# Filler matmuls on the tensor engine through the attention tail, the routing phase and the run-up to the experts

A Trainium2 kernel in raw Bass, reviewed for correctness before it was run.

## The reference

~~~python
import numpy as np
import jax
import jax.numpy as jnp
def _softmax(x, axis=-1):
    return jax.nn.softmax(x, axis=axis)
def _gelu(x):
    return jax.nn.gelu(x, approximate=True)
def _silu(x):
    return jax.nn.silu(x)
def _sigmoid(x):
    return jax.nn.sigmoid(x)
def _layernorm(x, axis=-1, eps=1e-05):
    m = jnp.mean(x, axis=axis, keepdims=True)
    v = jnp.var(x, axis=axis, keepdims=True)
    return (x - m) / jnp.sqrt(v + eps)
def _scatter_add(tgt, idx, src, axis=0):
    return tgt.at[idx].add(src)
def _segment_sum(src, seg, n):
    return jax.ops.segment_sum(src, seg, n)
kernel_name = 'mk_xattn_ffn_d1_seqx_r4_39b0d5'
def setup_inputs(seed: int=0):
    np.random.seed(seed)
    _w = jnp.asarray
    def _rec_inputs():
        import jax
        import jax.numpy as jnp
        _rk = jax.random.key(seed)
        x = -0.0002928 + 1 * jax.random.normal(jax.random.fold_in(_rk, 1), (2, 1024, 256), jnp.float32)
        _lenS = 1024 - jax.random.randint(jax.random.fold_in(_rk, 7), (2,), 0, max(1, 1024 // 4) + 1, jnp.int32)
        _lenS2 = 64 - jax.random.randint(jax.random.fold_in(_rk, 8), (2,), 0, max(1, 64 // 4) + 1, jnp.int32)
        _ctx_1024P = jax.random.normal(jax.random.fold_in(_rk, 11), (2, 16, 256), jnp.float32)
        _ctx_1024c = jax.random.dirichlet(jax.random.fold_in(_rk, 511), 0.3 * jnp.ones((16,), jnp.float32), (2, 64))
        _ctx_1024t = jnp.einsum('bsk,bkd->bsd', _ctx_1024c, _ctx_1024P)
        _ctx_1024t = _ctx_1024t * jax.lax.rsqrt(jnp.mean(jnp.square(_ctx_1024t)) + 1e-12) * 0.953939
        ctx_1024 = -1.39393e-06 + 0.999914 * (_ctx_1024t + 0.3 * jax.random.normal(jax.random.fold_in(_rk, 611), (2, 64, 256), jnp.float32))
        fside_BxS2_0 = jax.random.uniform(jax.random.fold_in(_rk, 12), (2, 64), jnp.float32, 0.0, 9)
        return (x, ctx_1024, fside_BxS2_0)
    x, ctx_1024, fside_BxS2_0 = _rec_inputs()
    def _L0_xattn_setup():
        import jax, jax.numpy as jnp
        import numpy as np
        B, N, E, H = (2, 512, 256, 16)
        HD = E // H
        key = jax.random.key(seed)
        ks = jax.random.split(key, 8)
        query = jax.random.normal(ks[0], (B, N, E), dtype=jnp.float32)
        k_in = jax.random.normal(ks[1], (B, N, E), dtype=jnp.float32)
        v_in = jax.random.normal(ks[2], (B, N, E), dtype=jnp.float32)
        key_abundance = jax.random.randint(ks[3], (B, N), 1, 10).astype(jnp.float32)
        in_proj_weight = jax.random.normal(ks[4], (3 * E, HD * H), dtype=jnp.float32) * (1.0 / np.sqrt(E))
        in_proj_bias = jax.random.normal(ks[5], (3 * HD * H,), dtype=jnp.float32) * 0.02
        out_proj_weight = jax.random.normal(ks[6], (E, HD * H), dtype=jnp.float32) * (1.0 / np.sqrt(E))
        out_proj_bias = jax.random.normal(ks[7], (E,), dtype=jnp.float32) * 0.02
        return {'query': query, 'key': k_in, 'value': v_in, 'key_abundance': key_abundance, 'in_proj_weight': in_proj_weight, 'in_proj_bias': in_proj_bias, 'out_proj_weight': out_proj_weight, 'out_proj_bias': out_proj_bias, 'num_heads': H}
    _L0_xattn_all = _L0_xattn_setup()
    _L0_xattn_in = {k: v for k, v in _L0_xattn_all.items() if k in ('in_proj_weight', 'in_proj_bias', 'out_proj_weight', 'out_proj_bias')}
    del _L0_xattn_all
    def _L0_ffn_setup():
        import jax, jax.numpy as jnp
        import numpy as np
        TOP_K = 2
        NUM_EXPERTS = 8
        DIM = 256
        HIDDEN = 704
        BS, SLEN = (2, 256)
        def _grouped_ffn(x, w1, w2, w3, counts):
            num_experts = w1.shape[0]
            ends = jnp.cumsum(counts)
            starts = ends - counts
            t = jnp.arange(x.shape[0])
            out = jnp.zeros((x.shape[0], w2.shape[-1]), x.dtype)
            for e in range(num_experts):
                m = ((t >= starts[e]) & (t < ends[e])).astype(x.dtype)[:, None]
                xe = x * m
                h = jax.nn.silu(xe @ w1[e]) * (xe @ w3[e])
                out = out + h @ w2[e] * m
            return out
        key = jax.random.key(seed)
        k = jax.random.split(key, 5)
        std = 0.02
        return {'x': jax.random.normal(k[0], (BS, SLEN, DIM), jnp.float32), 'gate_w': jax.random.normal(k[1], (NUM_EXPERTS, DIM), jnp.float32) * std, 'expert_bias': jnp.zeros((NUM_EXPERTS,), jnp.float32), 'w1': jax.random.normal(k[2], (NUM_EXPERTS, DIM, HIDDEN), jnp.float32) * std, 'w2': jax.random.normal(k[3], (NUM_EXPERTS, HIDDEN, DIM), jnp.float32) * std, 'w3': jax.random.normal(k[4], (NUM_EXPERTS, DIM, HIDDEN), jnp.float32) * std}
    _L0_ffn_all = _L0_ffn_setup()
    _L0_ffn_in = {k: v for k, v in _L0_ffn_all.items() if k in ('gate_w', 'expert_bias', 'w1', 'w2', 'w3')}
    del _L0_ffn_all
    return {'x': x, 'ctx_1024': ctx_1024, 'fside_BxS2_0': fside_BxS2_0, 'L0_xattn_in_proj_weight': _L0_xattn_in['in_proj_weight'], 'L0_xattn_in_proj_bias': _L0_xattn_in['in_proj_bias'], 'L0_xattn_out_proj_weight': _L0_xattn_in['out_proj_weight'], 'L0_xattn_out_proj_bias': _L0_xattn_in['out_proj_bias'], 'L0_ffn_gate_w': _L0_ffn_in['gate_w'], 'L0_ffn_expert_bias': _L0_ffn_in['expert_bias'], 'L0_ffn_w1': _L0_ffn_in['w1'], 'L0_ffn_w2': _L0_ffn_in['w2'], 'L0_ffn_w3': _L0_ffn_in['w3']}
def reference(x, ctx_1024, fside_BxS2_0, L0_xattn_in_proj_weight, L0_xattn_in_proj_bias, L0_xattn_out_proj_weight, L0_xattn_out_proj_bias, L0_ffn_gate_w, L0_ffn_expert_bias, L0_ffn_w1, L0_ffn_w2, L0_ffn_w3):
    import jax
    import jax.numpy as jnp
    def _L0_xattn_ref(query, key, value, key_abundance, in_proj_weight, in_proj_bias, out_proj_weight, out_proj_bias, num_heads):
        import jax, jax.numpy as jnp
        import numpy as np
        B, N, E, H = (2, 512, 256, 16)
        HD = E // H
        b, n_q, e = query.shape
        n_k = key.shape[1]
        hd = in_proj_weight.shape[1] // num_heads
        w_q, w_k, w_v = jnp.split(in_proj_weight, 3, axis=0)
        b_q, b_k, b_v = jnp.split(in_proj_bias, 3, axis=0)
        q = query @ w_q.T + b_q
        k = key @ w_k.T + b_k
        v = value @ w_v.T + b_v
        q = q.reshape(b, n_q, num_heads, hd).transpose(0, 2, 1, 3)
        k = k.reshape(b, n_k, num_heads, hd).transpose(0, 2, 1, 3)
        v = v.reshape(b, n_k, num_heads, hd).transpose(0, 2, 1, 3)
        scale = 1.0 / jnp.sqrt(jnp.asarray(hd, dtype=q.dtype))
        scores = jnp.einsum('bhqd,bhkd->bhqk', q, k) * scale
        scores = scores + jnp.log(key_abundance)[:, None, None, :]
        attn = jax.nn.softmax(scores, axis=-1)
        out = jnp.einsum('bhqk,bhkd->bhqd', attn, v)
        out = out.transpose(0, 2, 1, 3).reshape(b, n_q, num_heads * hd)
        return out @ out_proj_weight.T + out_proj_bias
    def _L0_ffn_ref(x, gate_w, expert_bias, w1, w2, w3):
        import jax, jax.numpy as jnp
        import numpy as np
        TOP_K = 2
        NUM_EXPERTS = 8
        DIM = 256
        HIDDEN = 704
        BS, SLEN = (2, 256)
        def _grouped_ffn(x, w1, w2, w3, counts):
            num_experts = w1.shape[0]
            ends = jnp.cumsum(counts)
            starts = ends - counts
            t = jnp.arange(x.shape[0])
            out = jnp.zeros((x.shape[0], w2.shape[-1]), x.dtype)
            for e in range(num_experts):
                m = ((t >= starts[e]) & (t < ends[e])).astype(x.dtype)[:, None]
                xe = x * m
                h = jax.nn.silu(xe @ w1[e]) * (xe @ w3[e])
                out = out + h @ w2[e] * m
            return out
        bs, slen, dim = x.shape
        num_experts = gate_w.shape[0]
        xf = x.reshape(bs * slen, dim)
        scores = jax.nn.softmax((xf @ gate_w.T).astype(jnp.float32), axis=-1)
        _, sel = jax.lax.top_k(scores + expert_bias, TOP_K)
        top_scores = jnp.take_along_axis(scores, sel, axis=1).reshape(-1)
        sel_flat = sel.reshape(-1)
        counts = jnp.zeros((num_experts,), jnp.int32).at[sel_flat].add(1)
        order = jnp.argsort(sel_flat, stable=True)
        top_scores_sorted = top_scores[order]
        token_idx = order // TOP_K
        routed = xf[token_idx] * top_scores_sorted[:, None].astype(xf.dtype)
        routed_out = _grouped_ffn(routed, w1, w2, w3, counts)
        out = jnp.zeros_like(xf).at[token_idx].add(routed_out)
        return out.reshape(bs, slen, dim)
    x = x + _L0_xattn_ref(_layernorm(x, axis=-1), ctx_1024, ctx_1024, fside_BxS2_0, L0_xattn_in_proj_weight, L0_xattn_in_proj_bias, L0_xattn_out_proj_weight, L0_xattn_out_proj_bias, 16)
    x = x + _L0_ffn_ref(_layernorm(x, axis=-1), L0_ffn_gate_w, L0_ffn_expert_bias, L0_ffn_w1, L0_ffn_w2, L0_ffn_w3)
    return x
_drawn_inputs = setup_inputs
def setup_inputs(seed=0):
    import zlib
    import numpy as np
    out = dict(_drawn_inputs(seed))
    spreads = {'L0_ffn_expert_bias': (0.0, 0.8)}
    factors = {'L0_xattn_in_proj_bias': 3.339,
     'L0_xattn_out_proj_bias': 3.192,
     'L0_ffn_gate_w': 8.0,
     'L0_ffn_w1': 8.0,
     'L0_ffn_w2': 8.0,
     'L0_ffn_w3': 8.0}
    for name, (base, spread) in spreads.items():
        noise = np.random.default_rng([zlib.crc32(name.encode()), seed]).standard_normal(out[name].shape)
        drawn = base * np.exp(spread * noise) if base else spread * noise
        out[name] = jnp.asarray(drawn.astype(out[name].dtype))
    for name, factor in factors.items():
        out[name] = (out[name] * factor).astype(out[name].dtype)
    return out
~~~

## The kernel before

This version passed the check below.

Parts that the change does not touch are left out, as marked.

~~~python
from contextlib import ExitStack
import concourse.bass as bass
from concourse import mybir
ALU = mybir.AluOpType
ACT = mybir.ActivationFunctionType
F32 = mybir.dt.float32
F16 = mybir.dt.float16
I32 = mybir.dt.int32
AX = mybir.AxisListType
P = 128
LN_EPS = 1e-5
TINY = 1.2e-38
def xattn_moe(nc, x, ctx_in, abundance, w_in, b_in, w_out, b_out, gate_w, expert_bias, w1, w2, w3, out):
    B, N, D = x.shape
    S2 = ctx_in.shape[1]
    HD = 16
    H = D // HD
    E, _, F = w1.shape
    KD = D // P
    KF = (F + P - 1) // P
    FL = F - (KF - 1) * P
    UT = N // P
    T = B * UT
    TOK = B * N
    SL = H * S2
    HS = SL // 2
    TOPK = 2
    J = (TOK * TOPK + E * (P - 1)) // P
    NOUT = HD + 1
    W13 = KD * F
    W2H = KF // 2 * D
    HALF = W13 + W2H
    WE = 2 * HALF
    FH = F // 2
    XR = D + E
    assert B == 2 and KD == 2 and E == 8 and UT == 8 and KF == 6 and FL == P // 2
    with ExitStack() as stack:
        def sb(name, shape, dt=F32):
            return stack.enter_context(nc.sbuf_tensor(name, shape, dt))
        def sem(name):
            return stack.enter_context(nc.semaphore(name))
        table = nc.dram_tensor("table", [TOK, XR], F32, kind="Internal").ap()
        acc = nc.dram_tensor("acc", [TOK + P, D], F32, kind="Internal").ap()
# ... lines 44 to 47 left out
        ARENA = T * D + B * KD * SL
# ... lines 49 to 61 left out
        kb = take(B * SL, F16).rearrange("p (b c n) -> p b c n", b=B, c=H // 2)
        wq_hi, wq_lo = (take(KD * D, F16).rearrange("p (k n) -> p k n", k=KD) for _ in range(2))
        xT = [take(2 * KD * P, F16).rearrange("p (c t) -> p c t", t=P) for _ in range(2)]
        q16 = [take(SL, F16) for _ in range(2)]
# ... lines 66 to 94 left out
        EARLY = T - 2
        take = Region(arena)
        LC = (KF - 1) * P
# ... lines 98 to 104 left out
        y_sb = [xn2[i][:, :] for i in range(2)]
        score_w = sb("score_w", [P, E])
        slot_score = [sb(f"slot_score{i}", [P, 1]) for i in range(2)]
        get_now = [sb(f"get_now{i}", [P, 1], I32) for i in range(2)]
        put_now = [sb(f"put_now{i}", [P, 1], I32) for i in range(2)]
        ident = sb("ident", [P, P])
        ident16 = sb("ident16", [P, P], F16)
        ones16 = sb("ones16", [P, P], F16)
        shares16 = sb("shares16", [P, P], F16)
        low_rows = sb("low_rows", [P, 1])
        before_half = sb("before_half", [P, P], F16)
        iota_p = sb("iota_p", [P, P])
        tok_id = sb("tok_id", [P, T])
        pad_row = sb("pad_row", [P, 1])
        tie = sb("tie", [P, E, E])
        lower = sb("lower", [P, E, E])
        tile_edge = sb("tile_edge", [P, E, T])
        gateT = sb("gateT", [P, KD, E])
        woT = sb("woT", [P, KD, D])
        v_blk = sb("v_blk", [P, B, 8, 2 * NOUT])
        bo16 = sb("bo16", [P, D], F16)
        ebias = sb("ebias", [P, E])
        take = Region(w_hi[:, 3 * WE:(E - 1) * WE].bitcast(F32))
        prep = take(6 * D).rearrange("p (r d) -> p r d", r=6)
        wo_n = take(2 * D).rearrange("p (r d) -> p r d", r=2)
        ctx_n = take(D)
        wkT = take(KD * D).rearrange("p (k n) -> p k n", k=KD)
        wvT = take(KD * D).rearrange("p (k n) -> p k n", k=KD)
        ctxD = take(KD * B * P).rearrange("p (k b r s) -> p k b r s", k=KD, b=B, r=2)
        ctxT = take(KD * P)
        k_row, k_bias, q_bias, kq_prod = (take(D) for _ in range(4))
        k16 = take(SL, F16)
        gate_n = take(D)[0:E]
        rows3 = take(P)[0:3]
        cols3 = take(3)
        key_share = take(H)
        key_bias = take(H)
        pair_half = take(2)
        bv_row = take(D)[0:1]
        take = Region(w_lo[:, 3 * WE:(E - 1) * WE].bitcast(F32))
        bo_all = take(D)
        ab_log = take(1)
        ab_mask = take(B)
        bo_rest = take(D)
        ones_row = take(P)[0:1]
        head_mask = take(8)
        zero_rows = take(D)
        LN_GROUPS = [(0, 2), (2, 4), (4, 8), (8, T)]
        st_all = take(T * 6).rearrange("p (t n) -> p t n", t=T)
        mv_all = sb("mv_all", [P, T, 2])
        rs_all = sb("rs_all", [P, T])
        ve_all = sb("ve_all", [P, T])
        nmr_all = sb("nmr_all", [P, T])
        neg_half = sb("neg_half", [P, T])
        st2 = sb("st2", [P, 6])
        mv2 = sb("mv2", [P, 2])
        rs2 = sb("rs2", [P, 1])
        ve2 = sb("ve2", [P, 1])
        nmr2 = sb("nmr2", [P, 1])
        top = sb("top", [P, H])
        o_inv = sb("o_inv", [P, H])
        o_sb = sb("o_sb", [P, D])
        oT = sb("oT", [P, KD * P])
        xn2T = sb("xn2T", [P, KD * P])
        logits = sb("logits", [P, T, E])
        sel16 = sb("sel16", [P, T, E], F16)
        bank = [stack.enter_context(nc.psum_tensor(f"bank{i}", [P, 512], F32)) for i in range(2)]
        sc_ps = [stack.enter_context(nc.psum_tensor(f"sc{i}", [P, 1024], F32)) for i in range(2)]
        pt_ps2 = stack.enter_context(nc.psum_tensor("ptps", [P, 1024], F32))
        bk6, bk7 = bank
        k_ps = sc_ps[1][:, 0:D]
        kT_ps = sc_ps[1][:, 512:1024].bitcast(F16).rearrange("p (c n) -> p c n", n=P)
        qT_ps = [sc_ps[i][:, 512:1024].bitcast(F16).rearrange("p (c n) -> p c n", n=P) for i in range(2)]
        h1_ps = sc_ps[0][:, :].rearrange("p (c n) -> p c n", c=2)[:, :, 0:FH]
        h3_ps = sc_ps[1][:, :].rearrange("p (c n) -> p c n", c=2)[:, :, 0:FH]
        names = """consts ctx_load wkv_load wq_load wo_load row_loads kq_load bo_load eb_load x_first x_second x_load0 x_load1
            w_loads00 w_loads01 w_loads10 w_loads11 xn2_st0 xn2_st1 x2_st0 x2_st1 score_st zero_st
            cols_ps cols_sb ctxT_ps ctx_sb wkT_ps wkT_sb wvT_ps wvT_sb woT_ps woT_sb gT_ps gT_sb wqT_ps wq_hi_s wq_lo_s
            k_ps k_row_s k16_hi k16_lo k16_bias kt_ps kb_dve qt_ps qt_sb v_ps v_sb ab_floor ab_mask_s ab_log_s prep_dve bo_s
            ln1_stats ln1_mv ln1_ve ln1_rstd ln1_prod ln1_shift xn_first xn_ready ident16_s rows_load xt_ps xt_hi xt_lo q_ps q16_hi q16_lo
            qt_in0 qt_in1 s_ps smax ssub p_exp pt_ps pt_sb
            o_ps o_recip o_norm ot_ps ot_sb attn_ps x2_ready ln2_stats ln2_mv ln2_ve ln2_rstd ln2_shift xn2_ready
            x2t_ps x2t_sb logit_ps logit_sb whi wlo
            route exp_in exp_out silu_table scores_in selected prefix_ps oneh_ready slots_ps get_ready put_ready experts_ready
            get_idx gat0 gat1 put_idx put_done sc_tmp sc_ready x16_hi x16_lo gt_in0 gt_in1 h_ps silu_done h_ready h16_hi h16_lo
            ht_in0 ht_in1 y_ps y_ready copied carried_dve carried_pool carried_sp""".split()
        s = {n: sem(n) for n in names}
        w_loads = [[s["w_loads00"], s["w_loads01"]], [s["w_loads10"], s["w_loads11"]]]
        xn2_st = [s["xn2_st0"], s["xn2_st1"]]
        x2_st = [s["x2_st0"], s["x2_st1"]]
        gathered = [s["gat0"], s["gat1"]]
        gt_in = [s["gt_in0"], s["gt_in1"]]
        ht_in = [s["ht_in0"], s["ht_in1"]]
        qt_in = [s["qt_in0"], s["qt_in1"]]
        def landed(j, par):
            return 16 * ((j - par) // 2 + 1) if isinstance(j, int) else 8 * (j - par) + 16
        def loads_of(tt):
            return 16 * (tt // 2 + 1)
        def early_tile(t):
            return t + 4 if t >= 2 else 4
        def queries_landed(tt):
            return 16 * (tt // 2)
        STEPS = T + 4
        FIRST_X = LN_GROUPS[1][1]
        plan = [[], [], [0, 1], [0, 1], [0], [1, 0], [1, 1]] + [[0], [0, 1], [0], [1, 0], [1, 1]] + [[0]] + [[0, 1]] * 3 + [[]] * 4
        late = [[]] * T + [[0, 0], [1, 1], [], []]
        halves = [iter([(e, g) for e in range(E) for g in range(2)]) for _ in range(2)]
        placed = [0, 0]
        PIECES = []
        def add_piece(kind):
            PIECES.append((*next(halves[kind]), kind, placed[kind] % 2))
            placed[kind] += 1
            return len(PIECES) - 1
        for kind in (0, 1, 0, 1):
            add_piece(kind)
        AHEAD = len(PIECES)
        at_step = [[add_piece(kind) for kind in kinds] for kinds in plan]
        at_step[0:2] = [0, 1], [2, 3]
        LATE = len(PIECES)
        late_step = [[add_piece(kind) for kind in kinds] for kinds in late]
        assert len(at_step) == len(late_step) == STEPS
        assert len({p[:3] for p in PIECES}) == len(PIECES) == 4 * E and {p[0] for p in PIECES[LATE:]} == {E - 1}
        def rank(n):
            same = [m for m in range(n) if PIECES[m][2:] == PIECES[n][2:]]
            return len(same), same[-1] if same else None
        def piece_columns(n):
            e, g, kind, _ = PIECES[n]
            at = e * WE + g * HALF + kind * W13
            return slice(at, at + (W13, W2H)[kind])
        def load_piece(queue, n):
            e, g, kind, buf = PIECES[n]
            dst, loaded = stage[kind][buf], w_loads[kind][buf]
            if kind == 0:
                queue.dma_start(dst.rearrange("p (k f) -> p k f", k=KD), (w1, w3)[g][e].rearrange("(k p) f -> p k f", p=P))\
                    .then_inc(loaded, 16)
                return
            c0 = g * KF // 2 * P
            full = KF // 2 - g
            queue.dma_start(dst[:, 0:full * D].rearrange("p (c d) -> p c d", c=full),
                            w2[e][c0:c0 + full * P, :].rearrange("(c p) d -> p c d", p=P)).then_inc(loaded, 16)
            for r in range(2 * g):
                queue.dma_start(dst[r * FL:(r + 1) * FL, full * D:W2H], w2[e][F - FL:F, :]).then_inc(loaded, 16)
        def loads_landed(n):
            e, g, kind, buf = PIECES[n]
            return sum(16 * (1 if p[2] == 0 or p[1] == 0 else 3) for p in PIECES[:n + 1] if p[2:] == (kind, buf))
        def here(t, lag):
            return 0 <= t - lag < T
        def expert_steps(eng, step):
            for j in range(3):
                step(j, j % 2)
            with eng.Fori(1, (J - 5) // 2) as v:
                step(2 * v + 1, 1)
                step(2 * v + 2, 0)
            for j in range(J - 4, J + 2):
                step(j, j % 2)
        def carry(eng):
            names = {nc.vector.engine: "carried_dve", nc.gpsimd.engine: "carried_pool", nc.sync.engine: "carried_sp"}
            eng.sem_inc(s[names[eng.engine]], 1)
        def v_bank(b):
            return pt_ps2[:, b * 512:b * 512 + D]
        assert J % 2 == 1
        block = stack.enter_context(nc.Block())
        @block.sync
        def _(sp):
            sp.dma_start(ctx_n, ctx_in.rearrange("b s d -> (b s) d")).then_inc(s["ctx_load"], 16)
            w_in_v = w_in.rearrange("(r p) d -> p r d", p=P)
            for b in range(B):
                sp.dma_start(xs[:, b, :], x[b, 0:P, :]).then_inc(s["x_first"], 16)
            sp.dma_start(prep[:, 2:6, :], w_in_v[:, 2:6, :]).then_inc(s["wkv_load"], 16)
            sp.dma_start(prep[:, 0:2, :], w_in_v[:, 0:2, :]).then_inc(s["wq_load"], 16)
            for b in range(B):
                sp.dma_start(xs[:, B + b, :], x[b, P:2 * P, :]).then_inc(s["x_second"], 16)
            sp.dma_start(wo_n, w_out.rearrange("(r p) d -> p r d", p=P)).then_inc(s["wo_load"], 16)
            def queries_across(tt):
                sp.wait_ge(s["q16_hi"], tt + 1)
                sp.wait_ge(s["q16_lo"], tt + 1)
                sp.wait_ge(s["s_ps"], tt - 1)
                sp.dma_start_transpose(qT[tt % 2], q16[tt % 2]).then_inc(qt_in[tt % 2], 16)
            def load(n):
                if rank(n)[0]:
                    sp.wait_ge(s["whi"], rank(n)[1] + 1)
                    sp.wait_ge(s["wlo"], rank(n)[1] + 1)
                load_piece(sp, n)
            for b in range(B):
                sp.dma_start(xs[:, 2 * B + b:T:2, :], x[b, 2 * P:N, :].rearrange("(u p) d -> p u d", p=P))\
                    .then_inc(s[f"x_load{b}"], 16)
            for n in range(AHEAD):
                load(n)
            sp.wait_ge(s["consts"], N_CONST_PREP)
            sp.dma_start(acc[TOK:TOK + P, :], zero_rows).then_inc(s["zero_st"], 16)
            def step(t):
                if here(t, -2):
                    queries_across(t + 2)
                if here(t, 3):
                    bt = t - 3
                    sp.wait_ge(s["xn2_ready"], bt + 1)
                    sp.dma_start(table_v[bt % 2, bt // 2, :, 0:D], xn2[bt % 2][:, :]).then_inc(xn2_st[bt % 2], 16)
                if here(t, 2):
                    bt = t - 2
                    sp.wait_ge(s["x2_ready"], bt + 1)
                    sp.dma_start(acc_v[bt % 2, bt // 2], xs[:, bt, :]).then_inc(x2_st[bt % 2], 16)
                if t + 2 < STEPS:
                    for n in at_step[t + 2] + late_step[t + 2]:
                        load(n)
            for t in range(STEPS):
                step(t)
            sp.wait_ge(s["scores_in"], 2)
# ... lines 312 to 343 left out
        def _(pool):
# ... lines 345 to 373 left out
            const(pool.memset(ones_row[:, :], 1.0))
            const(pool.memset(ones16[:, :], 1.0))
            const(pool.memset(before_half[:, :], 0.5))
            const(pool.affine_select(out=before_half[:, :], in_=before_half[:, :], compare_op=ALU.is_gt, fill=0.0, base=0,
# ... lines 378 to 385 left out
            const(pool.iota(iota_p[:, :], pattern=[[1, P]], base=0, channel_multiplier=0,
                            allow_small_or_imprecise_dtypes=True))
            const(pool.iota(pad_row[:, :], pattern=[[0, 1]], base=TOK + 1, channel_multiplier=1,
                            allow_small_or_imprecise_dtypes=True))
            for b in range(B):
                const(pool.iota(tok_id[:, b:T:2], pattern=[[P, UT]], base=b * N + 1, channel_multiplier=1,
                                allow_small_or_imprecise_dtypes=True))
            const(pool.memset(lower[:, :, :], 1.0))
            const(pool.affine_select(out=lower[:, :, :], in_=lower[:, :, :], compare_op=ALU.is_gt, fill=0.0, base=0,
# ... lines 395 to 398 left out
            const(pool.iota(tile_edge[:, :, :], pattern=[[0, E], [P, T]], base=0, channel_multiplier=0,
                            allow_small_or_imprecise_dtypes=True))
            assert n_c[0] == N_CONST
            def weights_low(number, staged, cols):
# ... lines 403 to 487 left out
        def _(act):
# ... lines 489 to 531 left out
            act.wait_ge(s["wkT_ps"], 1)
            act.activation(wkT, sc_ps[0][:, 0:KD * D].rearrange("p (k n) -> p k n", k=KD), ACT.Copy).then_inc(s["wkT_sb"], 1)
            tokens_high(0)
            act.wait_ge(s["wqT_ps"], 1)
            act.activation(wq_hi, sc_ps[0][:, 512:512 + KD * D].rearrange("p (k n) -> p k n", k=KD), ACT.Copy)\
                .then_inc(s["wq_hi_s"], 1)
            rows_apply(1)
# ... lines 539 to 659 left out
        def _(dve):
# ... lines 661 to 710 left out
            dve.wait_ge(s["wq_hi_s"], 1)
            dve.tensor_tensor(wq_lo, sc_ps[0][:, 512:512 + KD * D].rearrange("p (k n) -> p k n", k=KD), wq_hi, ALU.subtract)\
                .then_inc(s["wq_lo_s"], 1)
            k16_v = k16.rearrange("p (c q e) -> p c q e", q=4, e=2 * HD)
# ... lines 715 to 781 left out
            def step(t):
# ... lines 783 to 786 left out
                if here(t, 0):
                    sv = sc_ps[t % 2][:, :].rearrange("p (h n) -> p h n", h=H)
                    if t >= 1:
                        dve.wait_ge(s["ssub"], t)
# ... lines 791 to 877 left out
            NP = T * TOPK
# ... lines 879 to 910 left out
                oh = tile_oh[:, j, :] if static else tile_oh[:, bass.ds(j, 1), :].rearrange("p u e -> p (u e)")
                dve.tensor_tensor(score_w[:, :], gx[par][:, D:XR], oh, ALU.mult).then_inc(s["sc_tmp"], 1)
                dve.wait_ge(s["sc_tmp"], j + 1)
                dve.tensor_reduce(slot_score[par][:, :], score_w[:, :], AX.X, ALU.add).then_inc(s["sc_ready"], 1)
                dve.wait_ge(s["sc_ready"], j + 1)
                dve.wait_ge(s["x16_hi"], j + 1)
                dve.tensor_tensor(x16[par][:, D:2 * D], gx[par][:, 0:D], x16[par][:, 0:D], ALU.subtract)\
                    .then_inc(s["x16_lo"], 1)
            slots(0, 0)
            slots(1, 1)
            def step(j, par):
                static = isinstance(j, int)
                if not static or j < J:
                    for c in range(2):
                        cc = slice(c * FH, (c + 1) * FH)
                        dve.wait_ge(s["silu_done"], 2 * j + c + 1)
                        dve.scalar_tensor_tensor(out=sil[par][:, cc], in0=h3_ps[:, c, :], scalar=slot_score[par][:, 0:1],
                                                 in1=sil[par][:, cc], op0=ALU.mult, op1=ALU.mult).then_inc(s["h_ready"], 1)
                    if not static or j + 2 < J:
                        slots(j + 2, par)
                    dve.wait_ge(s["h16_hi"], j + 1)
                    for a, b, at in ((LC, F, F), (0, FH, KF * P), (FH, LC, KF * P + FH)):
                        dve.tensor_tensor(hid16[par][:, at:at + b - a], sil[par][:, a:b], hid16[par][:, a:b], ALU.subtract)\
                            .then_inc(s["h16_lo"], 1)
                if not static or j >= 2:
                    dve.wait_ge(s["y_ps"], j - 1)
                    if not static or j >= 4:
                        dve.wait_ge(s["put_done"], 16 * (j - 3))
                    dve.tensor_copy(y_sb[par], bk7[:, 0:D]).then_inc(s["y_ready"], 1)
            expert_steps(dve, step)
        @block.tensor
        def _(pe):
            pe.wait_ge(s["consts"], 2)
            idt = ident[:, :]
            pe.wait_ge(s["ctx_load"], 16)
            for k in range(KD):
                ins = pe.transpose(bk6[:, k * P:(k + 1) * P], ctx_n[:, k * P:(k + 1) * P], idt)
            ins.then_inc(s["ctxT_ps"], 1)
            pe.wait_ge(s["rows_load"], 16 * 3)
            pe.transpose(pt_ps2[:, 0:3], rows3, ident[0:3, 0:3]).then_inc(s["cols_ps"], 1)
            def x_transpose(tt):
                if tt < FIRST_X:
                    pe.wait_ge(s["xn_first"], tt + 1)
                else:
                    pe.wait_ge(s["xn_ready"], tt + 1 - FIRST_X)
                if tt >= 1:
                    pe.wait_ge(s["xt_lo"], tt)
                else:
                    pe.wait_ge(s["ctx_sb"], 1)
                for k in range(KD):
                    ins = pe.transpose(bk6[:, k * P:(k + 1) * P], xn[tt % 2][:, k * P:(k + 1) * P], idt)
                ins.then_inc(s["xt_ps"], 1)
            def queries_over(tt):
                pe.wait_ge(s["ident16_s"], 1)
                pe.wait_ge(s["q16_hi"], tt + 1)
                pe.wait_ge(s["q16_lo"], tt + 1)
                for c in range(H // 2):
                    ins = pe.transpose(qT_ps[tt % 2][:, c, :], q16[tt % 2][:, c * P:(c + 1) * P], ident16[:, :])
                ins.then_inc(s["qt_ps"], 1)
            def queries(tt):
                pe.wait_ge(s["xt_lo"], tt + 1)
                if tt >= 1:
                    pe.wait_ge(s["q16_lo"], tt)
                for k in range(KD):
                    pe.matmul(bk7[:, 0:D], xT[tt % 2][:, k, :], wq_hi[:, k, :], start=k == 0, stop=False)
                    pe.matmul(bk7[:, 0:D], xT[tt % 2][:, KD + k, :], wq_hi[:, k, :], start=False, stop=False)
                    ins = pe.matmul(bk7[:, 0:D], xT[tt % 2][:, k, :], wq_lo[:, k, :], start=False, stop=k == KD - 1)
                ins.then_inc(s["q_ps"], 1)
            def across(o, parts, ready):
                for k in range(KD):
                    for r in range(2):
                        ins = pe.transpose(o[:, k * D + r * P:k * D + (r + 1) * P], parts[:, r, k * P:(k + 1) * P], idt)
                ins.then_inc(s[ready], 1)
            pe.wait_ge(s["wkv_load"], 16)
            across(sc_ps[0], prep[:, 2:4, :], "wkT_ps")
            x_transpose(0)
            pe.wait_ge(s["wq_load"], 16)
            across(sc_ps[0][:, 512:1024], prep[:, 0:2, :], "wqT_ps")
            pe.wait_ge(s["wkT_sb"], 1)
            for k in range(KD):
                ins = pe.matmul(k_ps, ctxT[:, k * P:(k + 1) * P], wkT[:, k, :], start=k == 0, stop=k == KD - 1)
            ins.then_inc(s["k_ps"], 1)
            x_transpose(1)
            pe.wait_ge(s["wq_lo_s"], 1)
            queries(0)
            pe.wait_ge(s["ident16_s"], 1)
            pe.wait_ge(s["k16_hi"], 1)
            pe.wait_ge(s["k16_lo"], 1)
            pe.wait_ge(s["k16_bias"], 2)
            for c in range(H // 2):
                ins = pe.transpose(kT_ps[:, c, :], k16[:, c * P:(c + 1) * P], ident16[:, :])
            ins.then_inc(s["kt_ps"], 1)
            queries_over(0)
            pe.wait_ge(s["row_loads"], 16 * ROW_DMAS)
            for k in range(KD):
                ins = pe.transpose(pt_ps2[:, 512 + k * E:512 + (k + 1) * E], gate_n[:, k * P:(k + 1) * P], ident[0:E, 0:E])
            ins.then_inc(s["gT_ps"], 1)
            queries(1)
            def values(b):
                for k in range(KD):
                    pe.matmul(v_bank(b), ctxD[:, k, b].rearrange("p r s -> p (r s)"), wvT[:, k, :], start=k == 0,
                              stop=False)
                pe.matmul(v_bank(b), ones_row[:, :], bv_row[:, :], start=False, stop=True).then_inc(s["v_ps"], 1)
            def first_step():
                x_transpose(2)
                pe.wait_ge(s["kb_dve"], 4)
                queries_over(1)
                pe.wait_ge(s["cols_sb"], 1)
                across(pt_ps2, prep[:, 4:6, :], "wvT_ps")
                queries(2)
                x_transpose(3)
                pe.wait_ge(s["wo_load"], 16)
                pe.wait_ge(s["gT_sb"], 1)
                across(pt_ps2[:, 512:1024], wo_n, "woT_ps")
                pe.wait_ge(s["wvT_sb"], 1)
                pe.wait_ge(s["ctx_sb"], 1 + KD)
                pe.wait_ge(s["consts"], N_CONST_PREP)
                values(0)
                queries(3)
                pe.wait_ge(s["woT_sb"], 1)
                values(1)
            def step(t):
                if here(t, 0):
                    if t >= 2:
                        pe.wait_ge(qt_in[t % 2], queries_landed(t))
                        pe.wait_ge(s["ssub"], t - 1)
                    else:
                        pe.wait_ge(s["qt_sb"], t + 1)
                        pe.wait_ge(s["kb_dve"], 2 * t + 2)
                    for c in range(H // 2):
                        ins = pe.matmul(sc_ps[t % 2][:, c * P:(c + 1) * P], qT[t % 2][:, c, :], kb[:, t % 2, c, :],
                                        start=True, stop=True)
                    ins.then_inc(s["s_ps"], 1)
                if t == 0:
                    first_step()
                    return
                if here(t, 4):
                    bt = t - 4
                    pe.wait_ge(s["xn2_ready"], bt + 1)
                    pe.wait_ge(s["pt_sb"], 2 * min(t - 1, T) - 1)
                    for k in range(KD):
                        ins = pe.transpose(pt_ps2[:, k * P:(k + 1) * P], xn2[bt % 2][:, k * P:(k + 1) * P], idt)
                    ins.then_inc(s["x2t_ps"], 1)
                if here(t, -4):
                    if t >= 3:
                        pe.wait_ge(s["x2_ready"], t - 2)
                    if t >= 5:
                        pe.wait_ge(s["logit_sb"], t - 4)
                    x_transpose(early_tile(t))
                if here(t, 2):
                    bt = t - 2
                    pe.wait_ge(s["pt_sb"], 2 * (bt + 1))
                    pe.wait_ge(s["q16_lo"], min(t + 3, T))
                    if bt >= 1:
                        pe.wait_ge(s["o_norm"], bt)
                    for j in range(8):
                        ins = pe.matmul(bk7[:, j * 2 * NOUT:(j + 1) * 2 * NOUT], probT[bt % 2][:, j * P:(j + 1) * P],
                                        v_blk[:, bt % 2, j, :], start=True, stop=True)
                    ins.then_inc(s["o_ps"], 1)
                if here(t, 4):
                    bt = t - 4
                    pe.wait_ge(s["x2t_sb"], bt + 1)
                    if here(t, -4):
                        pe.wait_ge(s["xt_lo"], t + 5)
                    if bt >= 1:
                        pe.wait_ge(s["logit_sb"], bt)
                    pe.wait_ge(s["x2_ready"], min(t - 2, T))
                    for k in range(KD):
                        ins = pe.matmul(bk6[:, 0:E], xn2T[:, k * P:(k + 1) * P], gateT[:, k, :],
                                        start=k == 0, stop=k == KD - 1)
                    ins.then_inc(s["logit_ps"], 1)
                if here(t, 1):
                    pe.wait_ge(s["p_exp"], t)
                    probs_over(t - 1, 0)
                if here(t, 2):
                    bt = t - 2
                    pe.wait_ge(s["o_norm"], bt + 1)
                    if bt >= 1:
                        pe.wait_ge(s["x2_ready"], bt)
                    if here(t, -4):
                        pe.wait_ge(s["xt_lo"], t + 5)
                    for k in range(KD):
                        ins = pe.transpose(bk6[:, (KD + k) * P:(KD + k + 1) * P], o_sb[:, k * P:(k + 1) * P], idt)
                    ins.then_inc(s["ot_ps"], 1)
                if here(t, -3):
                    queries(t + 3)
                if t == 1:
                    x_transpose(5)
                if here(t, 2):
                    bt = t - 2
                    pe.wait_ge(s["ot_sb"], bt + 1)
                    if t == 2:
                        pe.wait_ge(s["bo_s"], 1)
                        pe.wait_ge(s["woT_sb"], 1)
                    o = bk6[:, KD * P:2 * KD * P]
                    for k in range(KD):
                        pe.matmul(o, oT[:, k * P:(k + 1) * P], woT[:, k, :], start=k == 0, stop=False)
                    pe.matmul(o, shares16[:, :], bo16[:, :], start=False, stop=True).then_inc(s["attn_ps"], 1)
                if here(t, 1):
                    probs_over(t - 1, 1)
            def probs_over(bt, c):
                if bt >= 1:
                    pe.wait_ge(s["pt_sb"], 2 * bt)
                else:
                    pe.wait_ge(s["v_sb"], 4 * B)
                    pe.wait_ge(s["woT_sb"], 1)
                for q in range(4):
                    j = 4 * c + q
                    ins = pe.transpose(pt_ps2[:, j * P:(j + 1) * P], prob[bt % 2][:, j * P:(j + 1) * P], idt)
                ins.then_inc(s["pt_ps"], 1)
            for t in range(STEPS):
                step(t)
            pe.wait_ge(s["selected"], 2)
            def earlier_partitions(start):
                ins = pe.matmul(bk6[:, 0:T * E], before_half[:, :], sel16[:, :, :].rearrange("p t e -> p (t e)"),
                                start=start, stop=not start, skip_group_check=True)
                return ins
            earlier_partitions(True)
            for t in range(T - 1):
                pe.matmul(bk6[:, (t + 1) * E:T * E].rearrange("p (t e) -> p t e", e=E), ones16[:, :],
                          sel16[:, t:t + 1, :].broadcast_to([P, T - 1 - t, E]), start=False, stop=False,
                          skip_group_check=True)
            earlier_partitions(False)
            for t in range(T):
                ins = pe.matmul(bk7[:, 0:E], ones16[:, :], sel16[:, t, :], start=t == 0, stop=t == T - 1)
            ins.then_inc(s["prefix_ps"], 1)
            for n in range(T * TOPK):
                if n % T == 0:
                    pe.wait_ge(s["oneh_ready"], 2 + n // T)
                ins = pe.matmul(bk7[:, 64:64 + J], oneh_b[:, n, :], val_a[:, n, 0:J], start=n == 0,
                                stop=n == T * TOPK - 1)
            ins.then_inc(s["slots_ps"], 1)
            pe.wait_ge(s["experts_ready"], 1)
            pe.wait_ge(s["wlo"], len(PIECES))
            def step(j, par):
                static = isinstance(j, int)
                if not static or j < J:
                    col = slice(j, j + 1) if static else bass.ds(j, 1)
                    w_at = pe.value_load(tile_off[0:1, col], min_val=0, max_val=(E - 1) * WE)
                    pe.wait_ge(gt_in[par], landed(j, par))
                    for c in range(2):
                        if not static or j >= 1:
                            pe.wait_ge(s["h_ready"], 2 * j - 1 + c)
                        for ps, half in ((h1_ps, 0), (h3_ps, 1)):
                            for k in range(KD):
                                cols = bass.ds(w_at + (half * HALF + k * F + c * FH), FH)
                                pe.matmul(ps[:, c, :], gT[par][:, k, :], w_hi[:, cols], start=k == 0, stop=False)
                                pe.matmul(ps[:, c, :], gT[par][:, KD + k, :], w_hi[:, cols], start=False, stop=False)
                                ins = pe.matmul(ps[:, c, :], gT[par][:, k, :], w_lo[:, cols], start=False,
                                                stop=k == KD - 1)
                        ins.then_inc(s["h_ps"], 1)
                if not static or j >= 2:
                    colp = slice(j - 2, j - 1) if static else bass.ds(j - 2, 1)
                    w_before = pe.value_load(tile_off[0:1, colp], min_val=0, max_val=(E - 1) * WE)
                    pe.wait_ge(ht_in[par], landed(j - 2, par))
                    if not static or j >= 3:
                        pe.wait_ge(s["y_ready"], j - 2)
                    for c in range(KF):
                        off = W13 + c * D if c < KF // 2 else HALF + W13 + (c - KF // 2) * D
                        cols = bass.ds(w_before + off, D)
                        pe.matmul(bk7[:, 0:D], hT[par][:, c, :], w_hi[:, cols], start=c == 0, stop=False)
                        if c < KF - 1:
                            pe.matmul(bk7[:, 0:D], hT[par][:, KF + c, :], w_hi[:, cols], start=False, stop=False)
                        ins = pe.matmul(bk7[:, 0:D], hT[par][:, c, :], w_lo[:, cols], start=False, stop=c == KF - 1)
                    ins.then_inc(s["y_ps"], 1)
            expert_steps(pe, step)
N_CONST = 27
N_CONST_MASK = 6
N_CONST_EARLY = 9
N_CONST_PREP = 18
ROW_DMAS = 2
_INS = ["x", "ctx_1024", "fside_BxS2_0", "L0_xattn_in_proj_weight", "L0_xattn_in_proj_bias",
        "L0_xattn_out_proj_weight", "L0_xattn_out_proj_bias", "L0_ffn_gate_w", "L0_ffn_expert_bias",
        "L0_ffn_w1", "L0_ffn_w2", "L0_ffn_w3"]
def kernel(**inputs):
    import numpy as _np
    import concourse.bacc as _bacc
    from concourse import mybir as _mybir
    from concourse.bass_utils import run_bass_kernel_spmd as _run
    nc = _bacc.Bacc("TRN2", target_bir_lowering=False, num_devices=1)
    arrays, args = {}, []
    for name in _INS:
        a = _np.ascontiguousarray(inputs[name])
        arrays[f"in_{name}"] = a
        args.append(nc.dram_tensor(f"in_{name}", a.shape, _mybir.dt.from_np(a.dtype), kind="ExternalInput").ap())
    shape = inputs["x"].shape
    args.append(nc.dram_tensor("out_0", shape, _mybir.dt.float32, kind="ExternalOutput").ap())
    xattn_moe(nc, *args)
    r = _run(nc, [arrays], core_ids=[0])
    return r.results[0]["out_0"]
~~~

## The change

The tensor engine idles in the last four attention steps, around token routing, and before the first expert tile, so its clock gate falls back to half rate. The change adds `keep_clock(count)`, which issues `count` fp16 matmuls 512 columns wide whose result nobody uses, and places them before the waits where the engine would stand still. They multiply `ones16` by `wq_hi` into the lower half of `sc_ps[0]`, which the scores no longer need. Counts are chosen per gap, so the array should be warm when the real matmuls and the expert loop begin.

~~~diff
--- before.py
+++ after.py
@@ -204,8 +204,9 @@
             return t + 4 if t >= 2 else 4
         def queries_landed(tt):
             return 16 * (tt // 2)
         STEPS = T + 4
+        BEFORE_ROWS = [1, 2, 3, 10]
         FIRST_X = LN_GROUPS[1][1]
         plan = [[], [], [0, 1], [0, 1], [0], [1, 0], [1, 1]] + [[0], [0, 1], [0], [1, 0], [1, 1]] + [[0]] + [[0, 1]] * 3 + [[]] * 4
         late = [[]] * T + [[0, 0], [1, 1], [], []]
         halves = [iter([(e, g) for e in range(E) for g in range(2)]) for _ in range(2)]
@@ -1010,8 +1011,11 @@
                 for k in range(KD):
                     pe.matmul(v_bank(b), ctxD[:, k, b].rearrange("p r s -> p (r s)"), wvT[:, k, :], start=k == 0,
                               stop=False)
                 pe.matmul(v_bank(b), ones_row[:, :], bv_row[:, :], start=False, stop=True).then_inc(s["v_ps"], 1)
+            def keep_clock(count):
+                for _ in range(count):
+                    pe.matmul(sc_ps[0][:, 0:512], ones16[:, :], wq_hi.rearrange("p k n -> p (k n)"), start=True, stop=True)
             def first_step():
                 x_transpose(2)
                 pe.wait_ge(s["kb_dve"], 4)
                 queries_over(1)
@@ -1043,8 +1047,10 @@
                     ins.then_inc(s["s_ps"], 1)
                 if t == 0:
                     first_step()
                     return
+                if t >= T:
+                    keep_clock(BEFORE_ROWS[t - T])
                 if here(t, 4):
                     bt = t - 4
                     pe.wait_ge(s["xn2_ready"], bt + 1)
                     pe.wait_ge(s["pt_sb"], 2 * min(t - 1, T) - 1)
@@ -1058,8 +1064,10 @@
                         pe.wait_ge(s["logit_sb"], t - 4)
                     x_transpose(early_tile(t))
                 if here(t, 2):
                     bt = t - 2
+                    if t == T + 1:
+                        keep_clock(3)
                     pe.wait_ge(s["pt_sb"], 2 * (bt + 1))
                     pe.wait_ge(s["q16_lo"], min(t + 3, T))
                     if bt >= 1:
                         pe.wait_ge(s["o_norm"], bt)
@@ -1068,8 +1076,10 @@
                                         v_blk[:, bt % 2, j, :], start=True, stop=True)
                     ins.then_inc(s["o_ps"], 1)
                 if here(t, 4):
                     bt = t - 4
+                    if t >= T + 2:
+                        keep_clock(2)
                     pe.wait_ge(s["x2t_sb"], bt + 1)
                     if here(t, -4):
                         pe.wait_ge(s["xt_lo"], t + 5)
                     if bt >= 1:
@@ -1083,8 +1093,10 @@
                     pe.wait_ge(s["p_exp"], t)
                     probs_over(t - 1, 0)
                 if here(t, 2):
                     bt = t - 2
+                    if t >= T:
+                        keep_clock(2)
                     pe.wait_ge(s["o_norm"], bt + 1)
                     if bt >= 1:
                         pe.wait_ge(s["x2_ready"], bt)
                     if here(t, -4):
@@ -1097,8 +1109,10 @@
                 if t == 1:
                     x_transpose(5)
                 if here(t, 2):
                     bt = t - 2
+                    if t >= T:
+                        keep_clock(2)
                     pe.wait_ge(s["ot_sb"], bt + 1)
                     if t == 2:
                         pe.wait_ge(s["bo_s"], 1)
                         pe.wait_ge(s["woT_sb"], 1)
@@ -1119,8 +1133,9 @@
                     ins = pe.transpose(pt_ps2[:, j * P:(j + 1) * P], prob[bt % 2][:, j * P:(j + 1) * P], idt)
                 ins.then_inc(s["pt_ps"], 1)
             for t in range(STEPS):
                 step(t)
+            keep_clock(14)
             pe.wait_ge(s["selected"], 2)
             def earlier_partitions(start):
                 ins = pe.matmul(bk6[:, 0:T * E], before_half[:, :], sel16[:, :, :].rearrange("p t e -> p (t e)"),
                                 start=start, stop=not start, skip_group_check=True)
@@ -1133,14 +1148,16 @@
             earlier_partitions(False)
             for t in range(T):
                 ins = pe.matmul(bk7[:, 0:E], ones16[:, :], sel16[:, t, :], start=t == 0, stop=t == T - 1)
             ins.then_inc(s["prefix_ps"], 1)
+            keep_clock(24)
             for n in range(T * TOPK):
                 if n % T == 0:
                     pe.wait_ge(s["oneh_ready"], 2 + n // T)
                 ins = pe.matmul(bk7[:, 64:64 + J], oneh_b[:, n, :], val_a[:, n, 0:J], start=n == 0,
                                 stop=n == T * TOPK - 1)
             ins.then_inc(s["slots_ps"], 1)
+            keep_clock(26)
             pe.wait_ge(s["experts_ready"], 1)
             pe.wait_ge(s["wlo"], len(PIECES))
             def step(j, par):
                 static = isinstance(j, int)
~~~

## The check

The check is the build for the chip, then a run in the instruction-level simulator with its race detector on. The run must end, and the outputs must be finite and agree with the reference within bounds. The ways it can end:

A. it passes
B. a data race: two accesses to the same memory (SBUF, PSUM or DRAM) that nothing orders, a PSUM bank conflict among them
C. a semaphore race: a wait that different increments can meet, or an increment or clear that is not ordered with a wait and can change what the wait sees
D. deadlock or hang: instructions wait on each other for ever, whether the build finds the cycle, the simulator stops, or the run times out
E. NaN or inf turns up in an output or on the way
F. wrong values: finite, but they differ from the reference by more than the check allows
G. a read of memory that was never written or still holds another tile's data, or an access out of bounds
H. the build refuses the kernel: no space, an operand or instruction that the hardware rules do not allow, or a check of the builder such as low-precision accumulation
I. the chip stops the program with an error

## The review, before the run

**Step indexing (safe).** T = 16 and STEPS = 20, so `BEFORE_ROWS[t - T]` is indexed 0 to 3 in a list of four. The other guards fire at t = 16 to 19 only, inside `here` ranges that exist.

**Semaphores (safe).** `keep_clock` neither waits nor increments. No count changes, and every later PE wait is still met by work that does not depend on the fillers. No new cycle or semaphore race appears.

**Shapes (safe).** The stationary operand is fp16 [128,128] and the moving operand is fp16 [128, KD*D = 512]. The output is 512 fp32, exactly one 2 KiB bank. `start=True, stop=True` leaves no group open.

**Destination bank (safe).**
- The last score tile in `sc_ps[0]` is tile 14, and DVE reads it for the max and the subtract.
- The first filler is at t = 16. At t = 15 the PE passed `pe.wait_ge(s["p_exp"], t)`, that is 15 exponentials, which includes tile 14.
- The existing reuse wait on `ssub` shows that the subtract is the last reader of the scores, and the exponential follows it.
- Tile 15 is in `sc_ps[1]`, in other banks. Prefix counts and slots use bk6 and bk7.
- The next use of this bank is `h1_ps`, written by the PE itself with `start=k == 0`. ACT reads it only after `h_ps`. Filler values never reach the output.

**`ones16` (safe).** It is set directly after `ones_row`. The PE waited for `N_CONST_PREP` before `values(0)`, which itself reads `ones_row`. Counting back from 27, `iota_p` is about the 19th constant, so `ones16` lies within the first 18. Nothing shown rewrites it.

**`wq_hi` (least trust).** Its first write is ordered by `pe.wait_ge(s["wq_lo_s"], 1)`. Its lifetime is the problem. It comes from `take(...)` next to `kb`, `xT` and `q16`, and its last real reader was `queries(15)` at t = 12. Later the code says `take = Region(arena)`, so the arena is handed out again.

The sizes, in fp32 words per partition:
- The arena has T*D + B*KD*SL = 8192 words.
- `kb` 1024, `wq_hi` and `wq_lo` 512, `xT` 512, `q16` 1024 and, if it sits there, `qT` 1024 sum to 4096. That matches the second term exactly, with `xs` filling the first. `wq_hi` would then be near words 5120 to 5376.
- `oneh_b` alone is 32*128 fp16 = 2048 words. `val_a` takes at least 32*39 fp16. The pairwise [T,E,E] comparison takes about 1024 more per fp32 copy.
- The two weight arrays take 139 KB, so little SBUF is left outside the arena. The stages and the last expert's columns are still being filled during routing. Routing scratch therefore very probably lies in the arena, and probably over the old attention buffers.

If it does, no line orders all the new reads. `keep_clock(24)` runs after the PE has signalled `prefix_ps` and before it waits for `oneh_ready`. DVE builds `oneh_b` and `val_a` in that window. `keep_clock(14)` and the fillers at t = 18 and 19 run while selection may already be writing scratch. `keep_clock(26)` follows `slots_ps`, which frees DVE and GpSimd to fill index and gather buffers.

Before the change, a routing writer needed only to follow the last score matmul (`s_ps` = 16) to own those bytes. The change extends the read lifetime without telling any writer.

Expert buffers written after `h_ps` (`sil`, `hid16`, `hT`) would be harmless, because the PE increments `h_ps` after all fillers. It passes if only those cover `wq_hi`; the omitted layout cannot confirm that.

**NaN side effect.** Other data read as fp16 could put NaN in the dead bank. Where `h1_ps` lies it would be overwritten, but a check on intermediate values could see it.

Chances: A 40%, B 48%, C 1%, D 1%, E 5%, F 1%, G 2%, H 1%, I 1%.
Forecast: B.

## The result

The version failed with a data race.

~~~text
RaceCondition: Single-core race (core 0)
WRITE(arena) without proper synchronization with prior op READ(arena) which is PE instruction #811, but this WRITE is only synchronized with PE instructions through #787.
Prior Instruction I-3534 :  PE Matmult out=[dt.float32@sc0_set:[[1024, 128], [1, 512]]] in=[dt.float16@arena_set+10240:[[16384, 128], [1, 512]], dt.float16@ones16_set:[[128, 128], [1, 128]]] start_tensor_calc=True stop_tensor_calc=True tile_size=(128, 128) tile_position=(0, 0) 
Current Instruction I-2084 : DVE TensorTensor wait:S[route]>=23 out=[dt.float32@arena_set+5120:[[8192, 128], [1, 256]]] in=[dt.float32@arena_set+5376:[[8192, 128], [1, 256]], dt.float32@arena_set+6456:[[8192, 128], [8, 16], [0, 2], [1, 8]]] op=AluOpType.mult  update:S[route]++1
~~~

## The repair

A later version passed the same check. Against the failing version:

~~~diff
--- before.py
+++ after.py
@@ -1008,19 +1008,19 @@
             ins.then_inc(s["gT_ps"], 1)
             queries(1)
             def values(b):
                 for k in range(KD):
                     pe.matmul(v_bank(b), ctxD[:, k, b].rearrange("p r s -> p (r s)"), wvT[:, k, :], start=k == 0,
                               stop=False)
                 pe.matmul(v_bank(b), ones_row[:, :], bv_row[:, :], start=False, stop=True).then_inc(s["v_ps"], 1)
             def keep_clock(count):
                 for _ in range(count):
-                    pe.matmul(sc_ps[0][:, 0:512], ones16[:, :], wq_hi.rearrange("p k n -> p (k n)"), start=True, stop=True)
+                    pe.matmul(sc_ps[0][:, 0:512], ones16[:, :], shares16[:, None, :].broadcast_to([P, 4, P]), start=True, stop=True)
             def first_step():
                 x_transpose(2)
                 pe.wait_ge(s["kb_dve"], 4)
                 queries_over(1)
                 pe.wait_ge(s["cols_sb"], 1)
                 across(pt_ps2, prep[:, 4:6, :], "wvT_ps")
                 queries(2)
                 x_transpose(3)
                 pe.wait_ge(s["wo_load"], 16)
~~~

## Why

**The fault.** The added helper reads `wq_hi`: `pe.matmul(sc_ps[0][:, 0:512], ones16[:, :], wq_hi.rearrange("p k n -> p (k n)"), start=True, stop=True)`. Before the change the last reader of `wq_hi` was `queries(15)`, issued at t = 12 by `if here(t, -3)`. The arena is later carved again by `take = Region(arena)`. The fillers read those bytes at t = 16 and later, and the change adds no signal that tells a new owner of the bytes to wait for them.

**The bytes are the same.**
- The PE reads fp16 elements from `arena_set+10240`, 512 of them. That is byte 20480, or fp32 words 5120 to 5375.
- The DVE write is 256 fp32 words from `arena_set+5120`, again words 5120 to 5375.
- The arena is T*D + B*KD*SL = 8192 words, the row step in the message. If `kb` (1024 words) starts at word 4096, `wq_hi` follows at 5120.

**The order of events.** The message says the write follows the PE only through #787, and the reader is #811. The gap is 24 instructions, #788 to #811. The PE code contains one run of exactly that shape: `ins.then_inc(s["prefix_ps"], 1)` followed by `keep_clock(24)`, with no wait between them.

So #787 fits the matmul that raises `prefix_ps`, and #811 fits the last of the 24 fillers. The run of 14 comes before the prefix matmuls and does not fit.

The DVE instruction also fits that window. Its second input has pattern `[8, 16], [0, 2], [1, 8]`, which is T by a repeat of TOPK by E, and it carries `S[route]>=23`. That looks like routing arithmetic on the prefix counts. Once `prefix_ps` has risen, DVE may run ahead while the PE is still issuing fillers. A write after a read with no semaphore between them is the reported race.

**The repair.** One line removes it. The moving operand becomes `shares16[:, None, :].broadcast_to([P, 4, P])`, still 512 columns.

`shares16` is made by `sb("shares16", [P, P], F16)`, so it owns its storage and is not cut from the arena. The PE already reads it at t = 2 as an operand in `pe.matmul(o, shares16[:, :], bo16[:, :], start=False, stop=True)`, long before the first filler. This cures the race: the late read of recycled bytes no longer exists.

**What has nothing to do with it.** The repair leaves alone every count and position of `keep_clock`, the list `BEFORE_ROWS`, the destination `sc_ps[0][:, 0:512]` and the stationary `ones16`. With all of them in place the later version passed.

**Not settled.**
- The routing lines on DVE are left out, so the wait on `prefix_ps` and the name of the written tensor are inferred.
- The numbering rule of PE instructions is not printed. Counting the matmuls and transposes of the tensor block from one, fillers included, makes the matmul that raises `prefix_ps` number 787, which agrees with the match of 24.
- Whether the runs of 14 or 26, or the fillers in steps 16 to 19, would also have raced with some other write is unknown, since one report is shown. The reported write is ordered after #787, and so after the fillers in steps 16 to 19 and the run of 14.

## On a chip

By the code, this race would most likely leave the output unharmed: the PE only reads the arena, so the DVE write stays intact, and a filler that reads changed bytes puts its result in a bank nobody reads before the experts. The expert matmuls then write `h1_ps` with `start=k == 0`, and the PSUM page says that such a matmul overwrites the data instead of adding to it. No chip run is shown.

## The review in hindsight

The forecast was right, in letter and cause. The deciding step was to ask how long the operand lives, not only whether it had been written: "Its lifetime is the problem." The sizes of the `take(...)` calls then put `wq_hi` "near words 5120 to 5376", which the tool's offsets confirm. The review also named the window, `keep_clock(24)` after `prefix_ps` and before `oneh_ready`, and the count 787 to 811 fits it.

One detail was not confirmed. It named `oneh_b` and `val_a` as what DVE builds there; the reported writer is a 256-word product in the `route` chain, with a second input read as T by TOPK by E. The one report does not say whether those two buffers overlap as well.

It also wrote that, before the change, a routing writer "needed only to follow the last score matmul (`s_ps` = 16)". That holds, since the PE issues that matmul after `queries(15)`. For `wq_hi` alone the earlier `q_ps` of `queries(15)` would have been enough; the score matmul reads `qT` and `kb`.

## What to carry to other kernels

An instruction whose result is thrown away still reads its operands, and that read must be ordered against every later owner of the bytes. When a change adds a late read of an old buffer, find its former last reader and check whether its storage is carved again afterwards, as `Region(arena)` does here. For filler work take operands from storage that is already written and is neither handed out nor written again while the fillers run; in the repair above, changing that one operand was enough to pass the check. A wait on a signal raised before the fillers does not cover what the fillers read.
